# Attention input transposes moved from TensorE, ScalarE and VectorE to SP-issued DMA transposes of fp16 halves, with new hand-offs between ScalarE, GpSimd, SP and TensorE

A Trainium2 kernel in raw Bass, reviewed for correctness before it was run.

## The reference

~~~python
import numpy as np
import jax
import jax.numpy as jnp
def _softmax(x, axis=-1):
    return jax.nn.softmax(x, axis=axis)
def _gelu(x):
    return jax.nn.gelu(x, approximate=True)
def _silu(x):
    return jax.nn.silu(x)
def _sigmoid(x):
    return jax.nn.sigmoid(x)
def _layernorm(x, axis=-1, eps=1e-05):
    m = jnp.mean(x, axis=axis, keepdims=True)
    v = jnp.var(x, axis=axis, keepdims=True)
    return (x - m) / jnp.sqrt(v + eps)
def _scatter_add(tgt, idx, src, axis=0):
    return tgt.at[idx].add(src)
def _segment_sum(src, seg, n):
    return jax.ops.segment_sum(src, seg, n)
kernel_name = 'mk_early_fusion_d1_tok_img1024_r4_64d3b9'
def setup_inputs(seed: int=0):
    np.random.seed(seed)
    _w = jnp.asarray
    def _rec_inputs():
        import jax
        import jax.numpy as jnp
        _rk = jax.random.key(seed)
        x = -0.000125008 + 0.999885 * jax.random.normal(jax.random.fold_in(_rk, 1), (8, 512, 256, 4), jnp.float32)
        txt = -8.03667e-05 + 0.656214 * jax.random.normal(jax.random.fold_in(_rk, 2), (8, 77, 256), jnp.float32)
        return (x, txt)
    x, txt = _rec_inputs()
    def _L0_tok_setup():
        import jax, jax.numpy as jnp
        import numpy as np
        key = jax.random.key(seed)
        k1, k2, k3 = jax.random.split(key, 3)
        B, H, I, O, Dp1 = (4, 512, 256, 256, 4)
        x = jax.random.normal(k1, (B, H, I, Dp1), dtype=jnp.float32)
        weight = 0.1 * jax.random.normal(k2, (O, Dp1), dtype=jnp.float32)
        weighted_sum = 0.1 * jax.random.normal(k3, (O, I), dtype=jnp.float32)
        return {'x': x, 'weight': weight, 'weighted_sum': weighted_sum}
    _L0_tok_all = _L0_tok_setup()
    _L0_tok_in = {k: v for k, v in _L0_tok_all.items() if k in ('weight', 'weighted_sum')}
    del _L0_tok_all
    def _L0_attn_setup():
        import jax, jax.numpy as jnp
        import numpy as np
        import math
        DIM = 256
        NUM_HEADS = 16
        HEAD_DIM = DIM // NUM_HEADS
        LOGIT_SCALE_MAX = math.log(1.0 / 0.01)
        EPS = 1e-12
        def _l2_normalize(t):
            n = jnp.sqrt(jnp.sum(t * t, axis=-1, keepdims=True))
            return t / jnp.maximum(n, EPS)
        key = jax.random.key(seed)
        ks = jax.random.split(key, 4)
        L, N, C = (256, 8, DIM)
        scale = HEAD_DIM ** (-0.5)
        x = jax.random.normal(ks[0], (L, N, C), dtype=jnp.float32)
        in_proj_weight = jax.random.normal(ks[1], (3 * C, C), dtype=jnp.float32) * scale
        in_proj_bias = jnp.zeros((3 * C,), dtype=jnp.float32)
        logit_scale = jnp.full((NUM_HEADS, 1, 1), math.log(10.0), dtype=jnp.float32)
        head_scale = jnp.ones((NUM_HEADS, 1, 1), dtype=jnp.float32)
        out_w = jax.random.normal(ks[2], (C, C), dtype=jnp.float32) * C ** (-0.5)
        out_b = jax.random.normal(ks[3], (C,), dtype=jnp.float32) * 0.01
        return {'x': x, 'in_proj_weight': in_proj_weight, 'in_proj_bias': in_proj_bias, 'logit_scale': logit_scale, 'head_scale': head_scale, 'out_w': out_w, 'out_b': out_b}
    _L0_attn_all = _L0_attn_setup()
    _L0_attn_in = {k: v for k, v in _L0_attn_all.items() if k in ('in_proj_weight', 'in_proj_bias', 'logit_scale', 'head_scale', 'out_w', 'out_b')}
    del _L0_attn_all
    def _L0_ffn_setup():
        import jax, jax.numpy as jnp
        import numpy as np
        D = 256
        H = 16
        HD = D // H
        L = 64
        E = 8
        B, T = (4, 512)
        EPS = 1e-06
        def _glorot(k, shape):
            fan_in, fan_out = (shape[-2], shape[-1])
            lim = np.sqrt(6.0 / (fan_in + fan_out)).astype(np.float32)
            return jax.random.uniform(k, shape, jnp.float32, -lim, lim)
        def _rmsnorm(x, gamma):
            return gamma * x * jax.lax.rsqrt(jnp.mean(x * x, axis=-1, keepdims=True) + EPS)
        key = jax.random.key(seed)
        ks = jax.random.split(key, 8)
        return {'x': jax.random.normal(ks[0], (B, T, D), jnp.float32), 'gamma1': jnp.ones((D,), jnp.float32), 'Wq': _glorot(ks[1], (D, D)), 'bq': jnp.zeros((D,), jnp.float32), 'Wdown': _glorot(ks[2], (D, L)), 'bdown': jnp.zeros((L,), jnp.float32), 'Wup': _glorot(ks[3], (L, 2 * D)), 'bup': jnp.zeros((2 * D,), jnp.float32), 'Wo': _glorot(ks[4], (D, D)), 'bo': jnp.zeros((D,), jnp.float32), 'gamma2': jnp.ones((D,), jnp.float32), 'Wg': _glorot(ks[5], (D, E)), 'bg': jnp.zeros((E,), jnp.float32), 'We': _glorot(ks[6], (E, D, D))}
    _L0_ffn_all = _L0_ffn_setup()
    _L0_ffn_in = {k: v for k, v in _L0_ffn_all.items() if k in ('gamma1', 'Wq', 'bq', 'Wdown', 'bdown', 'Wup', 'bup', 'Wo', 'bo', 'gamma2', 'Wg', 'bg', 'We')}
    del _L0_ffn_all
    return {'x': x, 'txt': txt, 'L0_tok_weight': _L0_tok_in['weight'], 'L0_tok_weighted_sum': _L0_tok_in['weighted_sum'], 'L0_attn_in_proj_weight': _L0_attn_in['in_proj_weight'], 'L0_attn_in_proj_bias': _L0_attn_in['in_proj_bias'], 'L0_attn_logit_scale': _L0_attn_in['logit_scale'], 'L0_attn_head_scale': _L0_attn_in['head_scale'], 'L0_attn_out_w': _L0_attn_in['out_w'], 'L0_attn_out_b': _L0_attn_in['out_b'], 'L0_ffn_gamma1': _L0_ffn_in['gamma1'], 'L0_ffn_Wq': _L0_ffn_in['Wq'], 'L0_ffn_bq': _L0_ffn_in['bq'], 'L0_ffn_Wdown': _L0_ffn_in['Wdown'], 'L0_ffn_bdown': _L0_ffn_in['bdown'], 'L0_ffn_Wup': _L0_ffn_in['Wup'], 'L0_ffn_bup': _L0_ffn_in['bup'], 'L0_ffn_Wo': _L0_ffn_in['Wo'], 'L0_ffn_bo': _L0_ffn_in['bo'], 'L0_ffn_gamma2': _L0_ffn_in['gamma2'], 'L0_ffn_Wg': _L0_ffn_in['Wg'], 'L0_ffn_bg': _L0_ffn_in['bg'], 'L0_ffn_We': _L0_ffn_in['We']}
def reference(x, txt, L0_tok_weight, L0_tok_weighted_sum, L0_attn_in_proj_weight, L0_attn_in_proj_bias, L0_attn_logit_scale, L0_attn_head_scale, L0_attn_out_w, L0_attn_out_b, L0_ffn_gamma1, L0_ffn_Wq, L0_ffn_bq, L0_ffn_Wdown, L0_ffn_bdown, L0_ffn_Wup, L0_ffn_bup, L0_ffn_Wo, L0_ffn_bo, L0_ffn_gamma2, L0_ffn_Wg, L0_ffn_bg, L0_ffn_We):
    import jax
    import jax.numpy as jnp
    def _L0_tok_ref(x, weight, weighted_sum):
        import jax, jax.numpy as jnp
        import numpy as np
        return jnp.einsum('bhid,oi,od->bho', x, weighted_sum, weight)
    def _L0_attn_ref(x, in_proj_weight, in_proj_bias, logit_scale, head_scale, out_w, out_b):
        import jax, jax.numpy as jnp
        import numpy as np
        import math
        DIM = 256
        NUM_HEADS = 16
        HEAD_DIM = DIM // NUM_HEADS
        LOGIT_SCALE_MAX = math.log(1.0 / 0.01)
        EPS = 1e-12
        def _l2_normalize(t):
            n = jnp.sqrt(jnp.sum(t * t, axis=-1, keepdims=True))
            return t / jnp.maximum(n, EPS)
        L, N, C = x.shape
        H, hd = (NUM_HEADS, HEAD_DIM)
        qkv = x @ in_proj_weight.T + in_proj_bias
        q, k, v = jnp.split(qkv, 3, axis=-1)
        def to_heads(t):
            return t.reshape(L, N, H, hd).transpose(1, 2, 0, 3)
        q, k, v = (to_heads(q), to_heads(k), to_heads(v))
        ls = jnp.exp(jnp.minimum(logit_scale, LOGIT_SCALE_MAX))
        attn = jnp.einsum('nhld,nhmd->nhlm', _l2_normalize(q), _l2_normalize(k)) * ls
        attn = jax.nn.softmax(attn, axis=-1)
        o = jnp.einsum('nhlm,nhmd->nhld', attn, v)
        o = o * head_scale
        o = o.transpose(2, 0, 1, 3).reshape(L, N, C)
        return o @ out_w.T + out_b
    def _L0_ffn_ref(x, gamma1, Wq, bq, Wdown, bdown, Wup, bup, Wo, bo, gamma2, Wg, bg, We):
        import jax, jax.numpy as jnp
        import numpy as np
        D = 256
        H = 16
        HD = D // H
        L = 64
        E = 8
        B, T = (4, 512)
        EPS = 1e-06
        def _glorot(k, shape):
            fan_in, fan_out = (shape[-2], shape[-1])
            lim = np.sqrt(6.0 / (fan_in + fan_out)).astype(np.float32)
            return jax.random.uniform(k, shape, jnp.float32, -lim, lim)
        def _rmsnorm(x, gamma):
            return gamma * x * jax.lax.rsqrt(jnp.mean(x * x, axis=-1, keepdims=True) + EPS)
        b, t = (x.shape[0], x.shape[1])
        h = _rmsnorm(x, gamma1)
        q = (h @ Wq + bq).reshape(b, t, H, HD)
        kv = ((h @ Wdown + bdown) @ Wup + bup).reshape(b, t, H, 2 * HD)
        k, v = jnp.split(kv, 2, axis=-1)
        att = jnp.einsum('bthd,btgd->bthg', q, k) / np.sqrt(HD).astype(np.float32)
        att = jax.nn.softmax(att, axis=-1)
        out = jnp.einsum('bthg,btgd->bthd', att, v).reshape(b, t, D)
        x = x + (out @ Wo + bo)
        h2 = _rmsnorm(x, gamma2)
        gate = jax.nn.softmax(h2 @ Wg + bg, axis=-1)
        combined = jnp.einsum('btd,edf,bte->btf', h2, We, gate)
        return x + combined
    h = _L0_tok_ref(x, L0_tok_weight, L0_tok_weighted_sum)
    h = jnp.concatenate([h, txt], axis=1)
    h = h + _L0_attn_ref(_layernorm(h, axis=-1), L0_attn_in_proj_weight, L0_attn_in_proj_bias, L0_attn_logit_scale, L0_attn_head_scale, L0_attn_out_w, L0_attn_out_b)
    h = h + _L0_ffn_ref(_layernorm(h, axis=-1), L0_ffn_gamma1, L0_ffn_Wq, L0_ffn_bq, L0_ffn_Wdown, L0_ffn_bdown, L0_ffn_Wup, L0_ffn_bup, L0_ffn_Wo, L0_ffn_bo, L0_ffn_gamma2, L0_ffn_Wg, L0_ffn_bg, L0_ffn_We)
    return h
_drawn_inputs = setup_inputs
def setup_inputs(seed=0):
    import zlib
    import numpy as np
    out = dict(_drawn_inputs(seed))
    spreads = {'L0_attn_in_proj_bias': (0.0, 0.1),
     'L0_attn_logit_scale': (2.3025851249694824, 0.2),
     'L0_attn_head_scale': (1.0, 0.2),
     'L0_ffn_gamma1': (1.0, 0.6),
     'L0_ffn_bq': (0.0, 0.8),
     'L0_ffn_bdown': (0.0, 0.8),
     'L0_ffn_bup': (0.0, 0.694),
     'L0_ffn_bo': (0.0, 0.277),
     'L0_ffn_gamma2': (1.0, 0.2),
     'L0_ffn_bg': (0.0, 0.8)}
    factors = {'L0_attn_out_b': 8.0}
    for name, (base, spread) in spreads.items():
        noise = np.random.default_rng([zlib.crc32(name.encode()), seed]).standard_normal(out[name].shape)
        drawn = base * np.exp(spread * noise) if base else spread * noise
        out[name] = jnp.asarray(drawn.astype(out[name].dtype))
    for name, factor in factors.items():
        out[name] = (out[name] * factor).astype(out[name].dtype)
    return out
~~~

## The kernel before

This version passed the check below.

Parts that the change does not touch are left out, as marked.

~~~python
import concourse.bass as bass
from concourse import mybir
from contextlib import ExitStack
F32 = mybir.dt.float32
BF16 = mybir.dt.bfloat16
F16 = mybir.dt.float16
U32 = mybir.dt.uint32
I32 = mybir.dt.int32
ALU = mybir.AluOpType
ACT = mybir.ActivationFunctionType
AX = mybir.AxisListType
P = 128
B = 8
N_IMG, N_TXT = 512, 77
D = 256
KC = D // P
H, HD = 16, 16
FX = D * 4
XC = FX // P
IMG_TILES = N_IMG * B // P
TOKENS = (N_IMG + N_TXT) * B
TILES = -(-TOKENS // P)
TAIL = TOKENS - (TILES - 1) * P
LAT = 64
E = 8
BIG = float(2 ** 120)
RSQRT_MAGIC = 0x5F3759DF
LN_EPS, RMS_EPS = 1e-5, 1e-6
MEAN, RS, NM, RR = range(4)
NR = MEAN
SH = 16.0
ROOT = 27.0 / 8
XB = 6
XT = 3
MIX = 4
MIX0 = 3
HEAD = range(TILES - 4, TILES + 2)
AHEAD = 4
WS = 256.0
NBIAS = 3 * D + D + D + D + E
BC = -(-NBIAS // P)
# ... lines 42 to 71 left out
def build(nc, x, txt, wst_in, w_rep, in_w, logit, head, out_w, g1, wq, wd, bd, wu, bu, bv, bo, bq, bg,
          wo, g2, wg, we, biases, bscale_c, ident_c, amask_c, fmask_c, out):
    with ExitStack() as ctx, ExitStack() as phase1:
        def sb(name, shape, dt=F32, stack=ctx):
            return stack.enter_context(nc.sbuf_tensor(name, shape, dt))
        def halves(name, shape):
            return sb(name + "_h", shape, F16), sb(name + "_l", shape, F16)
        def sem(name):
            return ctx.enter_context(nc.semaphore(name))
# ... lines 81 to 107 left out
        ln_eps = sb("ln_eps", [P, 1])
        rms_eps = sb("rms_eps", [P, 1])
        rms_ws = sb("rms_ws", [P, 1])
        kpad = sb("kpad", [P, H // 2, 4, HD])
        vaug = [sb(f"vaug{p}", [P, H, HD + 1]) for p in range(2)]
        lat = sb("lat", [LAT, P])
        lat_h = sb("lat_h", [P, P], F16)
        lat_l = sb("lat_l", [LAT + 2, P], F16)
        qraw = sb("qraw", [P, D])
        qpad = sb("qpad", [P, H, 32])
        v48 = [sb(f"v48_{p}", [P, 16, 48]) for p in range(2)]
        xn = sb("xn", [P, D])
        xt = [halves(f"xt{p}", [P, KC, P]) for p in range(2)]
        sq = sb("sq", [P, 2 * H, HD])
        ss = sb("ss", [P, 2 * H])
        half_ss = sb("half_ss", [P, 2 * H])
        shifted = sb("shifted", [P, 2 * H])
        rn = sb("rn", [P, 2 * H])
        rt = sb("rt", [P, 2 * H])
        kr = [sb(f"kr{p}", [P, D]) for p in range(2)]
        def sb1(name, shape, dt=F32):
            return sb(name, shape, dt, phase1)
        def halves1(name, shape):
            return sb1(name + "_h", shape, F16), sb1(name + "_l", shape, F16)
        wst = sb1("wst", [P, 2, D])
# ... lines 133 to 161 left out
        bank = [ctx.enter_context(nc.psum_tensor(f"bank{n}", [P, 512], F32)) for n in range(8)]
        def product(dst, a_h, a_l, b_h, b_l, chunks, start=True, stop=True):
# ... lines 164 to 167 left out
            return last
        def rows_times(dst, t_h, t_l, w_h, w_l, bias=None):
            last = product(dst, lambda c: t_h[:, c, :], lambda c: t_l[:, c, :], w_h, w_l, KC, stop=bias is None)
            if bias is not None:
# ... lines 172 to 202 left out
        pieces += [(outw, outw_h, outw_l, "head", c, slice(0, D)) for c in range(KC)]
        attn_pieces = len(pieces)
        pieces += [(wq_s, wq_h, wq_l, "g1", c, slice(0, D)) for c in range(KC)]
        pieces += [(wd_s, wd_h, wd_l, "g1", c, slice(0, 2 * LAT)) for c in range(KC)]
        pieces += [(wo_s, wo_h, wo_l, "one", c, slice(0, D)) for c in range(KC)]
        pieces += [(wg_s, wg_h, wg_l, "g2", c, slice(0, E)) for c in range(KC)]
        ffn_pieces = len(pieces)
        pieces += [(we_s, we_h, we_l, "g2", c, slice(2 * k, 2 * k + 2)) for c in range(KC) for k in range(E // 2)]
        due = {10: range(0, 2), 11: range(2, 4), 12: range(4, 6), 15: range(6, 8), 16: range(8, 10), 17: range(10, 12),
               18: range(12, 14)}
        due |= {20 + k: range(14 + k, 15 + k) for k in range(len(pieces) - 14)}
        WU_AT, TXT_AT, BIAS_AT, LS_AT, BVEC_AT, ENTRY = 19, 5, 13, 20, 22, 25
        names = ("ls_ready", "a_xn", "a_xnps", "a_xth", "a_xtl", "a_qkm", "a_vm", "a_sq", "a_qkr", "a_v", "a_ss", "a_half",
                 "a_shift", "a_guess", "a_qk", "a_qkt", "a_s", "a_max", "a_sub", "a_exp", "a_prt", "a_av", "a_rsum",
                 "a_on", "a_onps", "a_onh", "a_onl", "a_out", "a_h", "half_ready", "a_mean", "a_keep", "p_newton", "p_rn", "p_kpad", "p_bias",
                 "bvec_ps", "bvec_ready")
        (ls_ready, a_xn, a_xnps, a_xth, a_xtl, a_qkm, a_vm, a_sq, a_qkr, a_v, a_ss, a_half,
         a_shift, a_guess, a_qk, a_qkt, a_s, a_max, a_sub, a_exp, a_prt, a_av, a_rsum,
         a_on, a_onps, a_onh, a_onl, a_out, a_h, half_ready, a_mean, a_keep, p_newton, p_rn, p_kpad, p_bias,
         bvec_ps, bvec_ready) = map(sem, names)
        b_xt, b_qk, b_v, b_s, b_o, b_ot = bank[0], (bank[1], bank[7]), *bank[2:6]
        b_out = b_ot[:, D:2 * D]
        def attn_pe(pe):
            def sums(i, p, half):
                if not real(i, -1):
                    return
                if half == 0:
                    settle(pe, c_in)
                    pe.wait_ge(a_prt, i)
                    pe.wait_ge(a_v, i)
                for h in range(half * 8, half * 8 + 8):
                    for j in range(4):
                        q = slice(32 * j, 32 * j + 32)
# ... lines 236 to 255 left out
            def body(i, p, part=None):
                if part == 3:
                    return turned(i)
                if real(i, 0):
                    pe.wait_ge(a_qkt, i + 1)
                    wait(pe, a_sub, i)
                    nc.tensor.matmul(b_s[:, :], am[:, 0:P], am[:, P:], start=True, stop=True,
                                     skip_group_check=True)
                    scores(range(0, 4))
                if real(i, 0):
                    scores(range(4, 8)).then_inc(a_s, 1)
                sums(i, p, 0)
                sums(i, p, 1)
                if real(i, 2):
                    pe.wait_ge(a_xtl, i + 3)
                    wait(pe, a_qk, i + 1)
                    rows_times(b_qk[p][:, :], *xt[p], lambda c: inw_h[:, c, 0:2 * D],
                               lambda c: inw_l[:, c, 0:2 * D], slice(0, 2 * D)).then_inc(a_qkm, 1)
                if real(i, 1):
                    pe.wait_ge(a_xtl, i + 2)
                    wait(pe, a_v, i + 1)
                    rows_times(b_v[:, 0:D], *xt[1 - p], lambda c: inw_h[:, c, 2 * D:3 * D],
                               lambda c: inw_l[:, c, 2 * D:3 * D]).then_inc(a_vm, 1)
                if real(i, 3):
                    pe.wait_ge(a_xn, i + 4)
                    wait(pe, a_xtl, i + 3)
                    for c in range(KC):
                        last = nc.tensor.transpose(b_xt[:, c * P:(c + 1) * P], xn[:, c * P:(c + 1) * P], ident[:, :])
                    last.then_inc(a_xnps, 1)
                if real(i, -2):
                    pe.wait_ge(a_onl, i - 1)
                    wait(pe, a_h, i - 2)
                    if isinstance(i, int) and i == 2:
                        pe.wait_ge(bvec_ready, 1)
                    rows_times(b_out, on_h, on_l, lambda c: outw_h[:, c, :], lambda c: outw_l[:, c, :]).then_inc(a_out, 1)
                if part != 2:
                    turned(i)
            return body
        def attn_act(act):
            def turned(i):
                if real(i, -1):
                    act.wait_ge(a_onps, i)
                    wait(act, a_out, i - 1)
                    nc.scalar.activation(on_h[:, :, :], b_ot[:, 0:D], ACT.Copy).then_inc(a_onh, 1)
            def body(i, p, part=None):
                if part == 3:
                    return turned(i)
                if real(i, 3) and part != 1:
                    settle(act, tokw_ready)
                    wait(act, a_xnps, i + 3)
                    at = bass.ds(i + 3, 1)
                    nc.scalar.activation(xn[:, :], h_all[:, at, :].squeeze(1), ACT.Identity,
                                         bias=cf_all[:, at, NM:NM + 1].squeeze(1),
                                         scale=cf_all[:, at, RS:RS + 1].squeeze(1)).then_inc(a_xn, 1)
                if part == 0:
                    return
                if real(i, 0):
                    act.wait_ge(a_sub, i + 1)
                    wait(act, a_prt, i)
                    nc.scalar.activation(pr[:, :, :], sc[:, :, :], ACT.Exp).then_inc(a_exp, 1)
                if real(i, -3):
                    settle(act, tokw_ready)
                    act.wait_ge(a_h, i - 2)
                    wait(act, a_keep, i - 3)
                    at = bass.ds(i - 3, 1)
                    hi = h_all[:, at, :].squeeze(1)
                    nc.scalar.activation(moment[:, :], hi, ACT.Copy, scale=-1.0 / (SH * D),
                                         accum_out=cf_all[:, at, MEAN:MEAN + 1].squeeze(1)).then_inc(a_mean, 1)
                    settle(act, tokw_ready)
                    act.wait_ge(a_mean, i - 2)
                    nc.scalar.activation(moment[:, :], hi, ACT.Square, bias=cf_all[:, at, MEAN:MEAN + 1].squeeze(1), scale=1.0 / SH,
                                         accum_out=cf_all[:, at, RS:RS + 1].squeeze(1)).then_inc(a_keep, 1)
                if real(i, 2):
                    act.wait_ge(a_qkm, i + 3)
                    wait(act, a_ss, i + 2)
                    nc.scalar.activation(sq[:, :, :], b_qk[p][:, :], ACT.Square, scale=1.0 / WS).then_inc(a_sq, 1)
                    wait(act, p_kpad, i + 1)
                    nc.scalar.activation(kr[p][:, :], b_qk[p][:, D:2 * D], ACT.Copy, scale=ROOT * ROOT / WS).then_inc(a_qkr, 1)
                if real(i, 1):
                    act.wait_ge(a_vm, i + 2)
                    wait(act, a_av, i)
                    nc.scalar.activation(vaug[1 - p][:, :, 0:HD], b_v[:, 0:D], ACT.Copy, scale=1.0 / WS).then_inc(a_v, 1)
                if real(i, 3):
                    act.wait_ge(a_xnps, i + 4)
                    wait(act, a_vm, i + 2)
                    nc.scalar.activation(xt[1 - p][0][:, :, :], b_xt[:, 0:D], ACT.Copy).then_inc(a_xth, 1)
                if part != 2:
                    turned(i)
            return body
        def attn_dve(dve):
            s3 = b_s[:, :].rearrange("p (h m) -> p h m", h=H)
            o3 = b_o[:, 0:H * 17].rearrange("p (h d) -> p h d", d=17)
            def added(j):
                settle(dve, tokw_ready)
                dve.wait_ge(a_out, j + 1)
                dve.wait_ge(p_bias, j + 1)
                hj = h_all[:, bass.ds(j, 1), :].squeeze(1)
                nc.vector.scalar_tensor_tensor(out=hj, in0=b_out, scalar=1.0 / WS, in1=hj,
                                               op0=ALU.mult, op1=ALU.add).then_inc(a_h, 1)
            def body(i, p):
# ... lines 356 to 358 left out
                if real(i, 0):
                    dve.wait_ge(a_max, i + 1)
                    wait(dve, a_exp, i)
                    nc.vector.tensor_tensor(sc[:, :, :], s3, smax[:, :].unsqueeze(2).to_broadcast([P, H, 32]),
                                            ALU.subtract).then_inc(a_sub, 1)
                if real(i, -2):
                    dve.wait_ge(a_onh, i - 1)
                    wait(dve, a_out, i - 2)
                    nc.vector.tensor_tensor(on_l[:, :, :], b_ot[:, 0:D], on_h[:, :, :], ALU.subtract).then_inc(a_onl, 1)
                if real(i, -3):
                    added(i - 3)
# ... lines 370 to 380 left out
                if real(i, 1):
                    dve.wait_ge(a_qkr, i + 2)
                    dve.wait_ge(p_rn, i + 2)
                    nc.vector.tensor_tensor(qn[:, :, :], b_qk[1 - p][:, 0:D].rearrange("p (h d) -> p h d", d=HD),
# ... lines 385 to 390 left out
                if real(i, 2):
                    dve.wait_ge(a_sq, i + 3)
                    nc.vector.tensor_reduce(ss[:, :], sq[:, :, :], AX.X, ALU.add).then_inc(a_ss, 1)
                    dve.wait_ge(a_ss, i + 3)
                    nc.vector.scalar_tensor_tensor(out=half_ss[:, :], in0=ss[:, :], scalar=1e-24, in1=half_ls[:, :],
                                                   op0=ALU.max, op1=ALU.mult).then_inc(a_half, 1)
                    dve.wait_ge(a_half, i + 3)
                    nc.vector.tensor_scalar(shifted[:, :].bitcast(U32), half_ss[:, :].bitcast(U32), 1, None,
                                            ALU.logical_shift_right).then_inc(a_shift, 1)
                    dve.wait_ge(a_shift, i + 3)
                    nc.vector.tensor_scalar(rn[:, :].bitcast(I32), shifted[:, :].bitcast(I32), -1.0,
                                            float(RSQRT_MAGIC - (1 << 22)), ALU.mult, ALU.add).then_inc(a_guess, 1)
                if real(i, 3):
                    dve.wait_ge(a_xth, i + 4)
                    nc.vector.tensor_tensor(xt[1 - p][1][:, :, :], b_xt[:, 0:D], xt[1 - p][0][:, :, :],
                                            ALU.subtract).then_inc(a_xtl, 1)
                if isinstance(i, int) and i == TILES + 1:
                    added(i - 2)
            return body
        def attn_pool(pool):
            def body(i, p):
                if real(i, 2):
                    n = 9 * (i + 2)
                    k = 0
                    def step(op, last=False):
                        nonlocal k
                        k += 1
                        op.then_inc(p_rn if last else p_newton, 1)
                        if not last:
                            pool.wait_ge(p_newton, n + k)
                    pool.wait_ge(a_guess, i + 3)
                    step(nc.gpsimd.tensor_tensor(rt[:, :], rn[:, :], rn[:, :], ALU.mult))
                    step(nc.gpsimd.tensor_tensor(rt[:, :], rt[:, :], half_ss[:, :], ALU.mult))
                    step(nc.gpsimd.tensor_tensor(rt[:, :], rt[:, :], root_c[0][:, :], ALU.subtract))
# ... lines 425 to 427 left out
                    step(nc.gpsimd.tensor_tensor(rt[:, :], rn[:, :], rn[:, :], ALU.mult))
                    step(nc.gpsimd.tensor_tensor(rt[:, :], rt[:, :], half_ss[:, :], ALU.mult))
                    step(nc.gpsimd.tensor_tensor(rt[:, :], root_c[2][:, :], rt[:, :], ALU.subtract))
                    step(nc.gpsimd.tensor_tensor(rn[:, :], rn[:, :], rt[:, :], ALU.mult), last=True)
                    raw = kr[p]
                    settle(pool, consts_ready)
                    pool.wait_ge(a_qkr, i + 3)
                    pool.wait_ge(p_rn, i + 3)
                    wait(pool, a_qkt, i + 2)
                    nc.gpsimd.tensor_tensor(kpad[:, :, 0:4:3, :], raw[:, :].rearrange("p (a s d) -> p a s d", s=2, d=HD),
                                            rn[:, H:].rearrange("p (a s) -> p a s", s=2).unsqueeze(3).to_broadcast([P, 8, 2, HD]),
                                            ALU.mult).then_inc(p_kpad, 1)
                if real(i, 1):
                    if isinstance(i, int) and i == -1:
                        pool.wait_ge(bvec_ready, 1)
                    settle(pool, consts_ready)
                    pool.wait_ge(a_xn, i + 2)
                    hi = h_all[:, bass.ds(i + 1, 1), :].squeeze(1)
                    nc.gpsimd.tensor_tensor(hi, hi, bvec[:, :], ALU.add).then_inc(p_bias, 1)
            return body
        with nc.Block() as block:
            @block.sync
            def _(sp):
                sp.dma_start(wst[:, :, :], wst_in).then_inc(tokw_in, 16)
                sp.dma_start(wrep[:, :, :], w_rep.unsqueeze(0).to_broadcast([P, 4 * D])).then_inc(tokw_in, 16)
                def tile(i):
                    if i >= XB:
                        sp.wait_ge(lo_ready, i - XB + 1)
                    sp.dma_start(xbuf[i % XB][:, :, :], x[i * P:(i + 1) * P, :]).then_inc(x_in[i % XB], 16)
                def load(sem_in, *items):
                    for dst, src in items:
                        sp.dma_start(dst, src).then_inc(sem_in, 16)
                for i in range(4):
                    tile(i)
                full = TILES - 1 - IMG_TILES
                sp.wait_ge(txt_zero, 1)
                load(txt_in, (h_all[:, IMG_TILES:TILES - 1, :], txt[0:full * P, :].rearrange("(n p) f -> p n f", p=P)),
                     (h_all[0:TAIL, TILES - 1, :], txt[full * P:full * P + TAIL, :]))
                for i in range(4, IMG_TILES):
                    tile(i)
                    if i == BVEC_AT:
                        sp.wait_ge(parts_ready, 3)
                        for k in range(3):
                            sp.dma_start(brow[k:k + 1, :], bias_p[k][:, :]).then_inc(brow_in, 16)
                    if i == 5:
                        load(wa_in, (inw[:, :, :], in_w.rearrange("(c p) n -> p c n", p=P)),
# ... lines 474 to 484 left out
                        load(wf_in, (wo_s[:, :, :], wo.rearrange("(c p) n -> p c n", p=P)),
                             (wg_s[:, :, :], wg.rearrange("(c p) n -> p c n", p=P)), (bd_s[0:LAT, :], bd.unsqueeze(1)), (bd_s[LAT:P, :], bd.unsqueeze(1)))
                    if i == 11:
                        load(c_in, (ident[:, :], ident_c), (am_f[:, :], amask_c), (fm_f[:, :], fmask_c))
                    if 12 <= i < 20 and i % 2 == 0:
                        c, k = (i - 12) // 4, (i - 12) // 2 % 2
                        load(we_in, (we_s[:, c, 4 * k:4 * k + 4, :],
                                     we[4 * k:4 * k + 4, c * P:(c + 1) * P, :].rearrange("e p f -> p e f")))
                sp.wait_ge(bu_ready, 1)
                sp.dma_start(wu_b[LAT:LAT + 1, :], bu_h[LAT:LAT + 1, :]).then_inc(bu_in, 16)
                sp.dma_start(wu_b[LAT + 1:LAT + 2, :], bu_l[LAT:LAT + 1, :]).then_inc(bu_in, 16)
                sp.wait_ge(bu_in, 16 * 2)
            @block.scalar
            def _(act):
                act.wait_ge(consts_ready, 1)
                nc.scalar.activation(warm[:, :], ln_eps[:, :], ACT.Copy)
                def high(i):
                    act.wait_ge(x_in[i % XB], 16 * (i // XB + 1))
                    if i >= XT:
                        act.wait_ge(mix_done, i - XT + 1)
                    nc.scalar.activation(x_t[i % XT][0][:, :, :], xbuf[i % XB][:, :, :], ACT.Copy).then_inc(hi_ready, 1)
                def keep(i):
                    act.wait_ge(mix_done, i + 1)
                    nc.scalar.activation(h_all[:, i, :], bank[MIX0 + i % MIX][:, 0:D], ACT.Copy, scale=1.0 / WS).then_inc(h_ready, 1)
                def piece(n):
                    w, w_h, _, of, c, part = pieces[n]
# ... lines 511 to 518 left out
                    nc.scalar.activation(w_h[:, c, part], w[:, c, part], ACT.Identity,
                                         scale=gain[of][:, c:c + 1]).then_inc(w_hi, 1)
                attn = attn_act(act)
                high(0)
                for d in range(4):
                    act.wait_ge(tokw_f, d + 1)
                    nc.scalar.activation(tokw_h[:, 2 * d:2 * d + 2, :], tokw[:, 2 * d:2 * d + 2, :], ACT.Copy).then_inc(tokw_hi, 1)
                for i in range(1, IMG_TILES):
                    high(i)
                    if i >= XT:
                        keep(i - XT)
                    if i == LS_AT:
                        act.wait_ge(ls_min, 1)
                        nc.scalar.activation(inv_ls[:, :], ls[:, :], ACT.Exp, scale=-2.0).then_inc(ls_ready, 1)
                    if i == ENTRY:
                        act.wait_ge(nm_ready, 2)
# ... lines 535 to 542 left out
                    if i == WU_AT:
                        nc.scalar.activation(wu_c[0:LAT, :], wu_s[0:LAT, :], ACT.Copy)
                        nc.scalar.activation(wu_b[0:LAT, :], wu_s[0:LAT, :], ACT.Copy)
                        nc.scalar.activation(bu_h[LAT:LAT + 2, :], bu_s[LAT:LAT + 2, :], ACT.Copy)
                        nc.scalar.activation(wu_t[LAT:P, :], wu_s[LAT:P, :], ACT.Copy).then_inc(w_hi, 1)
                for i in range(IMG_TILES - XT, IMG_TILES):
                    keep(i)
            @block.gpsimd
            def _(pool):
                nc.gpsimd.memset(h_all[96:128, TILES - 1, :], 0.0).then_inc(txt_zero, 1)
                pool.wait_ge(txt_zero, 1)
                nc.gpsimd.memset(neghalf[:, :], -0.5)
# ... lines 555 to 576 left out
                wide = bv_s[:, :].unsqueeze(2).to_broadcast([P, KC, P])
                nc.gpsimd.tensor_copy(bv_h[:, :, :], wide).then_inc(bv_ready, 1)
                pool.wait_ge(bv_ready, 1)
                nc.gpsimd.tensor_tensor(bv_l[:, :, :], wide, bv_h[:, :, :], ALU.subtract).then_inc(bv_ready, 1)
                pool.wait_ge(wf_in, 16 * 11)
                nc.gpsimd.tensor_scalar(gain["g1"][:, :], g1_s[:, :], WS, None, ALU.mult)
                nc.gpsimd.tensor_scalar(gain["g2"][:, :], g2_s[:, :], WS, None, ALU.mult).then_inc(gains_ready, 1)
                pool.wait_ge(c_in, 16 * 3)
                nc.gpsimd.tensor_copy(am[:, :], am_f[:, :])
                nc.gpsimd.tensor_copy(fm[:, :], fm_f[:, :]).then_inc(consts_ready, 1)
                for lo in range(0, early, 8):
                    coefficients(pool, lo, lo + 8)
                attn_pool(pool)(-2, 0)
            @block.vector
            def _(dve):
                def low(i):
                    dve.wait_ge(hi_ready, i + 1)
                    nc.vector.tensor_tensor(x_t[i % XT][1][:, :, :], xbuf[i % XB][:, :, :], x_t[i % XT][0][:, :, :],
                                            ALU.subtract).then_inc(lo_ready, 1)
                def weight(d):
                    if d == 0:
                        dve.wait_ge(tokw_in, 32)
                    nc.vector.scalar_tensor_tensor(out=tokw[:, 2 * d:2 * d + 2, :], in0=wst[:, :, :], scalar=WS,
                                                   in1=wrep[:, d, :].unsqueeze(1).to_broadcast([P, 2, D]),
                                                   op0=ALU.mult, op1=ALU.mult).then_inc(tokw_f, 1)
                def weight_low(d):
                    dve.wait_ge(tokw_hi, d + 1)
                    nc.vector.tensor_tensor(tokw_l[:, 2 * d:2 * d + 2, :], tokw[:, 2 * d:2 * d + 2, :],
                                            tokw_h[:, 2 * d:2 * d + 2, :], ALU.subtract).then_inc(tokw_ready, 1)
                def stats(i, n, taken, kept):
                    nc.vector.bn_stats(st1[:, i, :], h_all[:, i, :]).then_inc(taken, 1)
                    dve.wait_ge(taken, n)
                    nc.vector.bn_aggr(cf_all[:, i, 0:2], st1[:, i, :]).then_inc(kept, 1)
                def take(i):
                    dve.wait_ge(h_ready, i + 1)
# ... lines 612 to 617 left out
                def piece(n):
                    w, w_h, w_l, of, c, part = pieces[n]
                    dve.wait_ge(w_hi, n + 1 if n < 14 else n + 2)
                    nc.vector.scalar_tensor_tensor(out=w_l[:, c, part], in0=w[:, c, part], scalar=gain[of][:, c:c + 1],
                                                   in1=w_h[:, c, part], op0=ALU.mult, op1=ALU.subtract).then_inc(w_lo, 1)
                def biases_split():
                    dve.wait_ge(b_in, 16 * 7)
# ... lines 625 to 647 left out
                for i in range(1, IMG_TILES):
# ... lines 649 to 655 left out
                    if i == LS_AT + 1:
                        nc.vector.memset(half_ls[:, H:2 * H], 0.5)
                        dve.wait_ge(ls_ready, 1)
                        nc.vector.tensor_scalar(half_ls[:, 0:H], inv_ls[:, :], 0.5 * WS * WS, None, ALU.mult).then_inc(half_ready, 1)
                    if i == BVEC_AT + 4:
                        dve.wait_ge(half_ready, 1)
                        dve.wait_ge(bvec_ps, 1)
                        nc.vector.tensor_scalar(bvec[:, :], bank[7][:, 0:D], 1.0 / WS, None, ALU.mult).then_inc(bvec_ready, 1)
                    if i == ENTRY + 3:
                        attn(-3, 1)
# ... lines 666 to 669 left out
                    if i == WU_AT:
                        dve.wait_ge(w_hi, 15)
                        nc.vector.tensor_tensor(wu_c[LAT:P, :], wu_s[LAT:P, :], wu_t[LAT:P, :], ALU.subtract)
                        nc.vector.tensor_tensor(bu_l[LAT:LAT + 2, :], bu_s[LAT:LAT + 2, :], bu_h[LAT:LAT + 2, :],
                                                ALU.subtract).then_inc(bu_ready, 1)
                for i in range(IMG_TILES - XT, IMG_TILES):
                    take(i)
# ... lines 677 to 776 left out
        def ffn_coefficients(pool, j):
            at = bass.ds(j, 1)
            if isinstance(j, int) and j == AHEAD:
                pool.wait_ge(p_all, AHEAD)
            nc.gpsimd.tensor_copy(mv3[:, :], cf_all[:, at, 0:2].squeeze(1)).then_inc(p_mv, 1)
            pool.wait_ge(p_mv, j + 1)
            nc.gpsimd.tensor_tensor(vtmp[:, :], mv3[:, 1:2], ln_eps[:, :], ALU.add).then_inc(p_var, 1)
            wait(pool, p_all, j)
            pool.wait_ge(p_var, j + 1)
            nc.gpsimd.tensor_tensor(cf[:, RS:RS + 1], vtmp[:, :], neghalf[:, 0:1], ALU.pow).then_inc(p_rs, 1)
            settle(pool, consts_ready)
            pool.wait_ge(p_rs, j + 1)
# ... lines 789 to 796 left out
            nc.gpsimd.tensor_tensor(cf[:, NR:NR + 1], ms2[:, :], cf[:, NM:NM + 1], ALU.mult)
            nc.gpsimd.tensor_tensor(cf[:, RR:RR + 1], ms2[:, :], cf[:, RS:RS + 1], ALU.mult).then_inc(p_rr, 1)
            settle(pool, consts_ready)
            pool.wait_ge(p_rr, j + 1)
            nc.gpsimd.tensor_copy(cf_all[:, at, :], cf[:, :].unsqueeze(1)).then_inc(p_all, 1)
        names = ("f_hn", "f_hnps", "f_hth", "f_htl", "f_q", "f_down", "f_lat", "f_qraw", "f_qpad", "f_kv", "f_kvt", "f_qt",
                 "f_s", "f_max", "f_sub", "f_exp", "f_prt", "f_av", "f_of", "f_rsum", "f_on", "f_onps", "f_onh", "f_onl",
# ... lines 804 to 811 left out
        EP = 2
        STEPS = E // EP
        def ffn_pe(pe):
            def experts(i, p, s):
                if real(i, -2):
                    wait(pe, f_comb, (i - 2) * STEPS + s - 1)
                    if isinstance(i, int) and i == 2 and s == 1:
                        pe.wait_ge(a_h, TILES)
                    rows_times(b_we[s % 2][:, :], *h2_t[p], lambda c: we_h[:, c, s * EP:(s + 1) * EP, :],
                               lambda c: we_l[:, c, s * EP:(s + 1) * EP, :]).then_inc(f_we, 1)
# ... lines 822 to 904 left out
        def ffn_act(act):
            def body(i, p, middle=None):
                if real(i, -1):
                    act.wait_ge(f_onps, i)
                    wait(act, f_wo, i - 1)
                    nc.scalar.activation(fon_h[:, :, :], b_turn[:, 0:D], ACT.Copy).then_inc(f_onh, 1)
                if real(i, 1):
                    act.wait_ge(f_q, i + 2)
                    wait(act, f_qpad, i + 1)
                    nc.scalar.activation(qraw[:, :], b_q[:, 0:D], ACT.Copy, scale=1.0 / WS).then_inc(f_qraw, 1)
                if real(i, 0):
                    act.wait_ge(f_sub, i + 1)
                    wait(act, f_prt, i)
                    nc.scalar.activation(pr[:, :, :], sc[:, :, :], ACT.Exp, scale=HD ** -0.5).then_inc(f_exp, 1)
                if real(i, 1):
                    act.wait_ge(f_down, i + 2)
# ... lines 921 to 923 left out
                    nc.scalar.activation(lat[:, :], b_down[0:LAT, :], ACT.Identity, bias=bd_s[0:LAT, :],
                                         scale=1.0 / WS).then_inc(f_lat, 1)
                if middle:
                    middle()
# ... lines 928 to 932 left out
                if real(i, 0):
# ... lines 934 to 937 left out
                    nc.scalar.activation(x1[:, :], h_all[:, at, :].squeeze(1), ACT.Identity,
                                         bias=cf_all[:, at, NM:NM + 1].squeeze(1),
                                         scale=cf_all[:, at, RS:RS + 1].squeeze(1)).then_inc(f_x1, 1)
                if real(i, -1):
                    act.wait_ge(f_h2ps, i)
                    wait(act, f_gate, i - 2)
                    wait(act, f_we, (i - 2) * STEPS)
                    nc.scalar.activation(h2_t[1 - p][0][:, :, :], b_turn[:, 0:D], ACT.Copy).then_inc(f_h2h, 1)
                if real(i, 2):
                    act.wait_ge(f_hnps, i + 3)
                    wait(act, f_down, i + 2)
                    nc.scalar.activation(hn_h[:, :, :], b_hn[:, 0:D], ACT.Copy).then_inc(f_hth, 1)
                if real(i, 3):
                    settle(act, ls_ready)
# ... lines 952 to 954 left out
                    nc.scalar.activation(hn[:, :], h_all[:, at, :].squeeze(1), ACT.Identity,
                                         bias=cf_all[:, at, NR:NR + 1].squeeze(1),
                                         scale=cf_all[:, at, RR:RR + 1].squeeze(1)).then_inc(f_hn, 1)
                if real(i, -1):
                    act.wait_ge(f_gmax, i)
# ... lines 960 to 963 left out
        def ffn_dve(dve):
# ... lines 965 to 983 left out
            def body(i, p, middle=None):
                if real(i, -1):
                    dve.wait_ge(f_onh, i)
                    nc.vector.tensor_tensor(fon_l[:, :, :], b_turn[:, 0:D], fon_h[:, :, :], ALU.subtract).then_inc(f_onl, 1)
                if real(i, 0):
                    dve.wait_ge(f_s, i + 1)
# ... lines 990 to 993 left out
                    nc.vector.tensor_tensor(sc[:, :, :], s3, smax[:, :].unsqueeze(2).to_broadcast([P, 16, 32]),
                                            ALU.subtract).then_inc(f_sub, 1)
                combine(i, p, 0)
                if real(i, 0):
# ... lines 998 to 1026 left out
                if real(i, -1):
                    dve.wait_ge(f_h2h, i)
                    nc.vector.tensor_tensor(h2_t[1 - p][1][:, :, :], b_turn[:, 0:D], h2_t[1 - p][0][:, :, :],
                                            ALU.subtract).then_inc(f_h2l, 1)
                if real(i, 0):
                    dve.wait_ge(f_rsum, i + 1)
# ... lines 1033 to 1035 left out
                if real(i, 2):
                    dve.wait_ge(f_hth, i + 3)
                    nc.vector.tensor_tensor(hn_l[:, :, :], b_hn[:, 0:D], hn_h[:, :, :], ALU.subtract).then_inc(f_htl, 1)
                if real(i, -1):
                    dve.wait_ge(f_gate, i)
# ... lines 1041 to 1054 left out
        def ffn_pool(pool):
            def body(i, p):
# ... lines 1057 to 1061 left out
                if real(i, 1):
                    pool.wait_ge(f_lat, i + 2)
                    wait(pool, f_kv, i + 1)
                    nc.gpsimd.tensor_tensor(lat_l[0:LAT, :], lat[:, :], lat_h[0:LAT, :], ALU.subtract).then_inc(p_latl, 1)
                if real(i, -1):
                    pool.wait_ge(f_ss2, i)
# ... lines 1068 to 1082 left out
        with nc.Block() as block:
# ... lines 1084 to 1101 left out
                body, head = attn_pool(pool), ffn_pool(pool)
                def tail(i):
                    body(i, i % 2)
                    if HEAD[0] - 4 <= i < HEAD[0]:
                        first_coefficients(pool, i - HEAD[0] + 4)
                    if i in HEAD:
                        turn = i - HEAD[0] - 3
                        head(turn, turn % 2)
                tiles_in_order(pool, body, 3, 3, start=-1, last_ahead=8, tail=tail)
                tiles_in_order(pool, head, 2, 3, last_ahead=AHEAD, start=3)
            @block.sync
            def _(sp):
                with sp.Fori(0, TILES - 1) as i:
                    sp.wait_ge(f_comb, (i + 1) * STEPS)
                    sp.dma_start(out[bass.ds(i * P, P), :], res[:, :]).then_inc(out_done, 16)
                sp.wait_ge(f_comb, TILES * STEPS)
                sp.dma_start(out[(TILES - 1) * P:TOKENS, :], res[0:TAIL, :]).then_inc(out_done, 16)
                sp.wait_ge(out_done, TILES * 16)
def kernel(**inputs):
    import numpy as np
    import concourse.bacc as bacc
    from concourse.bass_utils import run_bass_kernel_spmd
    a = {n: np.asarray(v) for n, v in inputs.items()}
    def rows(t):
        return np.ascontiguousarray(np.swapaxes(t, 0, 1)).reshape(t.shape[0] * t.shape[1], -1)
    def columns(v):
# ... lines 1128 to 1154 left out
    for name, v in arrays.items():
        put[f"in_{name}"] = np.ascontiguousarray(v)
        args[name] = nc.dram_tensor(f"in_{name}", v.shape, mybir.dt.from_np(v.dtype), kind="ExternalInput").ap()
    out = nc.dram_tensor("out", (TOKENS, D), F32, kind="ExternalOutput").ap()
# ... lines 1159 to 1163 left out
~~~

## The change

The change takes the 128x256 transpose of the normalised rows off TensorE and drops the two PSUM evacuations that followed it. ScalarE now writes the rows as an fp16 high half and as fp32, and GpSimd subtracts to form the fp16 low half. SP then sends both halves through DMA transposes into the double-buffered `xt`. Bank 0 is no longer needed for this, and the first two tiles are turned at the end of the first block so that the main loop starts with its operands on the way.

~~~diff
--- before.py
+++ after.py
@@ -116,8 +116,9 @@
         qraw = sb("qraw", [P, D])
         qpad = sb("qpad", [P, H, 32])
         v48 = [sb(f"v48_{p}", [P, 16, 48]) for p in range(2)]
         xn = sb("xn", [P, D])
+        xn_r = [halves(f"xn_r{p}", [P, D]) for p in range(2)]
         xt = [halves(f"xt{p}", [P, KC, P]) for p in range(2)]
         sq = sb("sq", [P, 2 * H, HD])
         ss = sb("ss", [P, 2 * H])
         half_ss = sb("half_ss", [P, 2 * H])
@@ -211,17 +212,17 @@
         due = {10: range(0, 2), 11: range(2, 4), 12: range(4, 6), 15: range(6, 8), 16: range(8, 10), 17: range(10, 12),
                18: range(12, 14)}
         due |= {20 + k: range(14 + k, 15 + k) for k in range(len(pieces) - 14)}
         WU_AT, TXT_AT, BIAS_AT, LS_AT, BVEC_AT, ENTRY = 19, 5, 13, 20, 22, 25
-        names = ("ls_ready", "a_xn", "a_xnps", "a_xth", "a_xtl", "a_qkm", "a_vm", "a_sq", "a_qkr", "a_v", "a_ss", "a_half",
+        names = ("ls_ready", "a_xn", "p_xnl", "xn_in", "a_qkm", "a_vm", "a_sq", "a_qkr", "a_v", "a_ss", "a_half",
                  "a_shift", "a_guess", "a_qk", "a_qkt", "a_s", "a_max", "a_sub", "a_exp", "a_prt", "a_av", "a_rsum",
                  "a_on", "a_onps", "a_onh", "a_onl", "a_out", "a_h", "half_ready", "a_mean", "a_keep", "p_newton", "p_rn", "p_kpad", "p_bias",
                  "bvec_ps", "bvec_ready")
-        (ls_ready, a_xn, a_xnps, a_xth, a_xtl, a_qkm, a_vm, a_sq, a_qkr, a_v, a_ss, a_half,
+        (ls_ready, a_xn, p_xnl, xn_in, a_qkm, a_vm, a_sq, a_qkr, a_v, a_ss, a_half,
          a_shift, a_guess, a_qk, a_qkt, a_s, a_max, a_sub, a_exp, a_prt, a_av, a_rsum,
          a_on, a_onps, a_onh, a_onl, a_out, a_h, half_ready, a_mean, a_keep, p_newton, p_rn, p_kpad, p_bias,
          bvec_ps, bvec_ready) = map(sem, names)
-        b_xt, b_qk, b_v, b_s, b_o, b_ot = bank[0], (bank[1], bank[7]), *bank[2:6]
+        b_qk, b_v, b_s, b_o, b_ot = (bank[1], bank[7]), *bank[2:6]
         b_out = b_ot[:, D:2 * D]
         def attn_pe(pe):
             def sums(i, p, half):
                 if not real(i, -1):
@@ -266,23 +267,17 @@
                     scores(range(4, 8)).then_inc(a_s, 1)
                 sums(i, p, 0)
                 sums(i, p, 1)
                 if real(i, 2):
-                    pe.wait_ge(a_xtl, i + 3)
+                    pe.wait_ge(xn_in, 32 * (i + 3))
                     wait(pe, a_qk, i + 1)
                     rows_times(b_qk[p][:, :], *xt[p], lambda c: inw_h[:, c, 0:2 * D],
                                lambda c: inw_l[:, c, 0:2 * D], slice(0, 2 * D)).then_inc(a_qkm, 1)
                 if real(i, 1):
-                    pe.wait_ge(a_xtl, i + 2)
+                    pe.wait_ge(xn_in, 32 * (i + 2))
                     wait(pe, a_v, i + 1)
                     rows_times(b_v[:, 0:D], *xt[1 - p], lambda c: inw_h[:, c, 2 * D:3 * D],
                                lambda c: inw_l[:, c, 2 * D:3 * D]).then_inc(a_vm, 1)
-                if real(i, 3):
-                    pe.wait_ge(a_xn, i + 4)
-                    wait(pe, a_xtl, i + 3)
-                    for c in range(KC):
-                        last = nc.tensor.transpose(b_xt[:, c * P:(c + 1) * P], xn[:, c * P:(c + 1) * P], ident[:, :])
-                    last.then_inc(a_xnps, 1)
                 if real(i, -2):
                     pe.wait_ge(a_onl, i - 1)
                     wait(pe, a_h, i - 2)
                     if isinstance(i, int) and i == 2:
@@ -301,13 +296,16 @@
                 if part == 3:
                     return turned(i)
                 if real(i, 3) and part != 1:
                     settle(act, tokw_ready)
-                    wait(act, a_xnps, i + 3)
+                    wait(act, p_xnl, i + 3)
+                    wait(act, xn_in, 32 * (i + 2))
                     at = bass.ds(i + 3, 1)
-                    nc.scalar.activation(xn[:, :], h_all[:, at, :].squeeze(1), ACT.Identity,
-                                         bias=cf_all[:, at, NM:NM + 1].squeeze(1),
-                                         scale=cf_all[:, at, RS:RS + 1].squeeze(1)).then_inc(a_xn, 1)
+                    for rows in (xn_r[1 - p][0], xn):
+                        last = nc.scalar.activation(rows[:, :], h_all[:, at, :].squeeze(1), ACT.Identity,
+                                                    bias=cf_all[:, at, NM:NM + 1].squeeze(1),
+                                                    scale=cf_all[:, at, RS:RS + 1].squeeze(1))
+                    last.then_inc(a_xn, 1)
                 if part == 0:
                     return
                 if real(i, 0):
                     act.wait_ge(a_sub, i + 1)
@@ -334,12 +332,8 @@
                 if real(i, 1):
                     act.wait_ge(a_vm, i + 2)
                     wait(act, a_av, i)
                     nc.scalar.activation(vaug[1 - p][:, :, 0:HD], b_v[:, 0:D], ACT.Copy, scale=1.0 / WS).then_inc(a_v, 1)
-                if real(i, 3):
-                    act.wait_ge(a_xnps, i + 4)
-                    wait(act, a_vm, i + 2)
-                    nc.scalar.activation(xt[1 - p][0][:, :, :], b_xt[:, 0:D], ACT.Copy).then_inc(a_xth, 1)
                 if part != 2:
                     turned(i)
             return body
         def attn_dve(dve):
@@ -399,17 +393,20 @@
                                             ALU.logical_shift_right).then_inc(a_shift, 1)
                     dve.wait_ge(a_shift, i + 3)
                     nc.vector.tensor_scalar(rn[:, :].bitcast(I32), shifted[:, :].bitcast(I32), -1.0,
                                             float(RSQRT_MAGIC - (1 << 22)), ALU.mult, ALU.add).then_inc(a_guess, 1)
-                if real(i, 3):
-                    dve.wait_ge(a_xth, i + 4)
-                    nc.vector.tensor_tensor(xt[1 - p][1][:, :, :], b_xt[:, 0:D], xt[1 - p][0][:, :, :],
-                                            ALU.subtract).then_inc(a_xtl, 1)
                 if isinstance(i, int) and i == TILES + 1:
                     added(i - 2)
             return body
         def attn_pool(pool):
+            def low(i, p):
+                if real(i, 3):
+                    pool.wait_ge(a_xn, i + 4)
+                    nc.gpsimd.tensor_tensor(xn_r[1 - p][1][:, :], xn[:, :], xn_r[1 - p][0][:, :], ALU.subtract).then_inc(p_xnl, 1)
             def body(i, p):
+                filling = isinstance(i, int) and i < 0
+                if filling:
+                    low(i, p)
                 if real(i, 2):
                     n = 9 * (i + 2)
                     k = 0
                     def step(op, last=False):
@@ -436,16 +433,24 @@
                     wait(pool, a_qkt, i + 2)
                     nc.gpsimd.tensor_tensor(kpad[:, :, 0:4:3, :], raw[:, :].rearrange("p (a s d) -> p a s d", s=2, d=HD),
                                             rn[:, H:].rearrange("p (a s) -> p a s", s=2).unsqueeze(3).to_broadcast([P, 8, 2, HD]),
                                             ALU.mult).then_inc(p_kpad, 1)
+                if not filling:
+                    low(i, p)
                 if real(i, 1):
                     if isinstance(i, int) and i == -1:
                         pool.wait_ge(bvec_ready, 1)
                     settle(pool, consts_ready)
                     pool.wait_ge(a_xn, i + 2)
                     hi = h_all[:, bass.ds(i + 1, 1), :].squeeze(1)
                     nc.gpsimd.tensor_tensor(hi, hi, bvec[:, :], ALU.add).then_inc(p_bias, 1)
             return body
+        def attn_turn(sp, j):
+            sp.wait_ge(a_xn, j + 1)
+            wait(sp, a_vm, j - 1)
+            sp.dma_start_transpose(xt[j % 2][0][:, :, :], xn_r[j % 2][0][:, :]).then_inc(xn_in, 16)
+            sp.wait_ge(p_xnl, j + 1)
+            sp.dma_start_transpose(xt[j % 2][1][:, :, :], xn_r[j % 2][1][:, :]).then_inc(xn_in, 16)
         with nc.Block() as block:
             @block.sync
             def _(sp):
                 sp.dma_start(wst[:, :, :], wst_in).then_inc(tokw_in, 16)
@@ -493,8 +498,10 @@
                 sp.wait_ge(bu_ready, 1)
                 sp.dma_start(wu_b[LAT:LAT + 1, :], bu_h[LAT:LAT + 1, :]).then_inc(bu_in, 16)
                 sp.dma_start(wu_b[LAT + 1:LAT + 2, :], bu_l[LAT:LAT + 1, :]).then_inc(bu_in, 16)
                 sp.wait_ge(bu_in, 16 * 2)
+                for j in range(2):
+                    attn_turn(sp, j)
             @block.scalar
             def _(act):
                 act.wait_ge(consts_ready, 1)
                 nc.scalar.activation(warm[:, :], ln_eps[:, :], ACT.Copy)
@@ -585,8 +592,9 @@
                 nc.gpsimd.tensor_copy(am[:, :], am_f[:, :])
                 nc.gpsimd.tensor_copy(fm[:, :], fm_f[:, :]).then_inc(consts_ready, 1)
                 for lo in range(0, early, 8):
                     coefficients(pool, lo, lo + 8)
+                attn_pool(pool)(-3, 1)
                 attn_pool(pool)(-2, 0)
             @block.vector
             def _(dve):
                 def low(i):
@@ -1110,8 +1118,10 @@
                 tiles_in_order(pool, body, 3, 3, start=-1, last_ahead=8, tail=tail)
                 tiles_in_order(pool, head, 2, 3, last_ahead=AHEAD, start=3)
             @block.sync
             def _(sp):
+                for j in range(2, TILES):
+                    attn_turn(sp, j)
                 with sp.Fori(0, TILES - 1) as i:
                     sp.wait_ge(f_comb, (i + 1) * STEPS)
                     sp.dma_start(out[bass.ds(i * P, P), :], res[:, :]).then_inc(out_done, 16)
                 sp.wait_ge(f_comb, TILES * STEPS)
~~~

## The check

The check is the build for the chip, then a run in the instruction-level simulator with its race detector on. The run must end, and the outputs must be finite and agree with the reference within bounds. The ways it can end:

A. it passes
B. a data race: two accesses to the same memory (SBUF, PSUM or DRAM) that nothing orders, a PSUM bank conflict among them
C. a semaphore race: a wait that different increments can meet, or an increment or clear that is not ordered with a wait and can change what the wait sees
D. deadlock or hang: instructions wait on each other for ever, whether the build finds the cycle, the simulator stops, or the run times out
E. NaN or inf turns up in an output or on the way
F. wrong values: finite, but they differ from the reference by more than the check allows
G. a read of memory that was never written or still holds another tile's data, or an access out of bounds
H. the build refuses the kernel: no space, an operand or instruction that the hardware rules do not allow, or a check of the builder such as low-precision accumulation
I. the chip stops the program with an error

## The review, before the run

**Row buffers.** For tile j, ScalarE writes `xn_r[j%2][0]` and then `xn`, with `a_xn` on the second write; the engine is in order. Overwriting `xn` waits for `p_xnl >= j`, so `low(j-1)` has read it. Overwriting `xn_r[j%2]` needs tile j-2's DMAs finished, and `wait(act, xn_in, 32 * (i + 2))` asks for 32*(j-1). GpSimd inherits that through `a_xn`. Parity agrees: `1 - p` is (i+3)%2 on ScalarE and GpSimd, `j % 2` on SP, and `xt[p]` / `xt[1 - p]` serve tiles i+2 and i+1 on TensorE.

**`xt` reuse.** `wait(sp, a_vm, j - 1)` covers tiles up to j-2, the last readers of that slot. Safe.

**`h_all`.** GpSimd's bias add still waits for `a_xn >= i + 2`, which follows both ScalarE reads. Safe.

**The shared counter `xn_in`.** Each tile issues two DMAs of 16, and TensorE waits for 32*(j+1) before the QK product of tile j. That is sound only if no DMA of tile j+1 can add to the counter before this wait is passed or the increments it counts have all arrived.

- *Steady state:* the high DMA of tile j+1 waits for `a_vm >= j`. That increment is the V product of tile j-1 in TensorE body j-2. The same body has already passed the QK wait for tile j. Closed for j >= 1.
- *Start:* for tile 1, `wait(sp, a_vm, j - 1)` asks for 0 and orders nothing. `a_xn >= 2` needs only `p_xnl >= 1`, and ScalarE's `xn_in` wait for tile 1 is also 0. The visible ScalarE body puts rows 1 ahead of the `a_qkm` wait for tile 0. So SP can issue high(1) while low(0) is in flight; SP itself never waits on `xn_in`.

TensorE's wait for tile 0 is `xn_in >= 32`. high(0) + low(0) meet it, but so do high(0) + high(1), or a mix of per-engine increments. In the latter case `xt[0][1]` is read before it has landed. The Trainium skill's DMA page says that completion is not FIFO per issuing engine, and that two DMAs in flight on one semaphore can fill each other's count. Actual timing probably favours low(0), but nothing orders it. The older code keeps one semaphore per slot for the same hazard (`x_in[i % XB]`). This is the place that deserves the least trust.

**Deadlock.** Steady state: rows i+3 wait for `low(i+2)`, at the end of GpSimd body i-1. That needs `a_guess`, `a_qkr` and `a_qkt` from bodies up to i-1. The visible waits have no cycle. In the first block, rows 1 now wait for `low(0)`, which follows every early `coefficients` call. If `early` needed tiles that ScalarE keeps only after rows 1, that would hang. The value is hidden. All 37 `attn_turn` calls precede the output loop on SP. The first `f_comb` comes after the last attention rows, so this is not circular.

**Transpose legality.** The dtype is 2-byte, there are 128 partitions, the issuer is SP and the destination is SBUF. All transposes are on one stream, so the crossbar corruption between streams does not apply. The [128, 256] to [128, 2, 128] form must mean chunk-by-chunk transposition, and 32-byte alignment depends on the allocator. Neither can be confirmed here.

**Numerics.** Both ScalarE writes evaluate the same expression, so low = fp32 - fp16 reproduces the old split. Layernormed values fit fp16 easily. GpSimd's fp32/fp16 subtract into fp16 already occurs for `lat_l`.

**Space.** About 2 KiB more per partition, and one semaphore fewer. Tail rows were already zeroed.

Chances: A 27%, B 4%, C 50%, D 8%, E 1%, F 3%, G 1%, H 5%, I 1%.

Forecast: C

## The result

The version failed with a semaphore race.

~~~text
SemaphoreRace: PE (I-1535) waits for semaphore $142 xn_in >= 32, which can be met by SP (I-152) (incremented it to 16), SP (I-154) (incremented it to 32) and also by SP (I-156) (incremented it to 48), SP (I-158) (incremented it to 64): on hardware the wait may pass after either.
~~~

## The repair

A later version passed the same check. Against the failing version:

~~~diff
--- before.py
+++ after.py
@@ -441,18 +441,19 @@
                         pool.wait_ge(bvec_ready, 1)
                     settle(pool, consts_ready)
                     pool.wait_ge(a_xn, i + 2)
                     hi = h_all[:, bass.ds(i + 1, 1), :].squeeze(1)
                     nc.gpsimd.tensor_tensor(hi, hi, bvec[:, :], ALU.add).then_inc(p_bias, 1)
             return body
         def attn_turn(sp, j):
             sp.wait_ge(a_xn, j + 1)
             wait(sp, a_vm, j - 1)
+            wait(sp, xn_in, 32 * j)
             sp.dma_start_transpose(xt[j % 2][0][:, :, :], xn_r[j % 2][0][:, :]).then_inc(xn_in, 16)
             sp.wait_ge(p_xnl, j + 1)
             sp.dma_start_transpose(xt[j % 2][1][:, :, :], xn_r[j % 2][1][:, :]).then_inc(xn_in, 16)
         with nc.Block() as block:
             @block.sync
             def _(sp):
                 sp.dma_start(wst[:, :, :], wst_in).then_inc(tokw_in, 16)
                 sp.dma_start(wrep[:, :, :], w_rep.unsqueeze(0).to_broadcast([P, 4 * D])).then_inc(tokw_in, 16)
                 def tile(i):
~~~

## Why

**The fault.** One counter, `xn_in`, numbers the completions of every tile, and at start-up nothing keeps tile 1's DMAs behind tile 0's completions or TensorE's wait for them.

Only `attn_turn` increments `xn_in`, twice per call and by 16 each time. In SP program order its first four increments are high(0) to 16, low(0) to 32, high(1) to 48 and low(1) to 64. These are the four SP instructions in the message.

TensorE waits for 32 before the QK product of tile 0: `pe.wait_ge(xn_in, 32 * (i + 3))` at i = -2. The V wait, `32 * (i + 2)` at i = -1, also asks for 32, but in the printed body it stands behind the QK wait of tile 1, which asks for 64. So the QK wait is the likely I-1535. The message does not name the line.

**Why tile 1 is free.** Each thing that high(1) and low(1) wait for can happen before TensorE passes that wait:

- `wait(sp, a_vm, j - 1)` asks for 0 at j = 1.
- `sp.wait_ge(a_xn, j + 1)` asks for 2. ScalarE writes rows 1 after `wait(act, p_xnl, i + 3)`, which asks for 1 at i = -2, and `wait(act, xn_in, 32 * (i + 2))`, which asks for 0. In the printed body the rows come before `act.wait_ge(a_qkm, i + 3)`.
- `sp.wait_ge(p_xnl, j + 1)` asks for 2. GpSimd's `low` for tile 1 waits only for `a_xn` at 2, because `if filling:` puts it first in the body.
- SP itself never waits on `xn_in`.

All four DMAs may therefore be in flight together. A count of 32 may be high(0) plus high(1), or a mixture, while part of `xt[0]` has not landed.

**Why the list ends at 64.** high(2) waits for `a_vm` at 1, the V product of tile 0 at i = -1. TensorE passed its waits for 32 and 64 before that product. In general `a_vm >= j - 1` implies that TensorE has already passed `xn_in >= 32 * j` for every j from 2 upwards. Only the pair of tiles 0 and 1 was open.

**The repair.** It is one line, `wait(sp, xn_in, 32 * j)`, ahead of the high DMA. At j = 1 SP waits for 32 with only tile 0's two DMAs issued, so 32 is their full sum. Every increment of tile 1 then follows that point, and a count of 32 or more proves that tile 0 has landed. This is a cure, not a silencing: the unordered overlap no longer exists. For j from 2 upwards the line asks for what `a_vm` already implied.

The same line settles ScalarE's `xn_in` wait for tile 2, which also asks for 32 before `xn_r[0]` is written again.

The `a_vm` wait has another task, guarding reuse of `xt`. The removal of TensorE's transposes and of `b_xt`, the shape of the transposes and the extra GpSimd call at -3 have nothing to do with the message. The repaired version kept them and passed.

A semaphore per slot, as in `x_in[i % XB]`, would also separate tiles 0 and 1 and let their transposes overlap (not run).

**Not settled.** The run stopped at the race, so nothing shows whether values would have been wrong. The ScalarE call sites of the first block are left out, so the real gap between low(0) and high(1) is unknown.

## On a chip

Yes, it could do harm: the Trainium skill's DMA page says that two DMAs in flight on one semaphore can fill each other's count, and reports stale data from this on trn2. Here TensorE could read parts of `xt[0]` that had not yet landed and give wrong Q and K rows for the first 128 tokens, with no error. How often the timing would allow it is not shown.

## The review in hindsight

The review named the cause and the right letter. The deciding step was to test the guard at its first trip instead of only in steady state: "for tile 1, `wait(sp, a_vm, j - 1)` asks for 0 and orders nothing", together with the same zero in ScalarE's `xn_in` wait.

It has two small flaws. Its paragraph on row buffers took `wait(act, xn_in, 32 * (i + 2))` as proof that tile j-2's DMAs are finished. For tile 2 that wait asks for the same 32 that tile 1's increments can supply, so it was open to the fault found later, under the shared counter.

Of tile 1's DMAs it also named only high(1) as entering the count. The waits of low(1), `a_xn` and `p_xnl` at 2, are equally free of TensorE, and the tool lists that increment as well.

## What to carry to other kernels

When several DMAs share one counting semaphore, check for each wait that no later DMA can be issued before the increments it counts have all arrived; the order in which one engine issues them is not enough. Evaluate every guard at the first trips, where an expression such as `j - 1` falls to 0 and orders nothing, even if the steady state is closed. Either let the issuer wait for the full count before it issues the next group, as the passing repair here does, or give each in-flight slot its own semaphore, as the Trainium skill's DMA page advises, and make the same check at each reuse of a slot.
